# A change to a kernel

A Trainium2 kernel in Tile for eight cores. Each change is traced through the code before it is run; then its result is given, and at the end why.

## The inputs

From the reference program:

~~~python
kernel_name = 'mk_audio_tower_d1_tok_aud1d1024_r4_793f22'
~~~

The reference program's inputs, by name, type and shape, before any split over the cores:

~~~text
x: bfloat16 [16, 4000]
L0_tok_W_h: bfloat16 [512, 32]
L0_tok_b_h: bfloat16 [512]
L0_tok_W_o: bfloat16 [256, 512]
L0_tok_b_o: bfloat16 [256]
L0_tok_W_r: bfloat16 [256, 32]
L0_tok_b_r: bfloat16 [256]
L0_attn_W_dq: bfloat16 [256, 64]
L0_attn_W_uq: bfloat16 [64, 256]
L0_attn_W_dkv: bfloat16 [256, 64]
L0_attn_W_uk: bfloat16 [64, 256]
L0_attn_W_uv: bfloat16 [64, 256]
L0_attn_W_o: bfloat16 [256, 256]
L0_ffn_router_w: bfloat16 [256, 8]
L0_ffn_router_b: bfloat16 [8]
L0_ffn_w1: bfloat16 [8, 256, 1024]
L0_ffn_b1: bfloat16 [8, 1024]
L0_ffn_w2: bfloat16 [8, 1024, 256]
L0_ffn_b2: bfloat16 [8, 256]
~~~

## The kernel

This version passes the check below.

~~~python
import concourse.bass as bass
import concourse.tile as tile
from concourse import mybir
BF = mybir.dt.bfloat16
F32 = mybir.dt.float32
ACT = mybir.ActivationFunctionType
ALU = mybir.AluOpType
AX = mybir.AxisListType
MESH = ("core_a", "core_b", "hbm")
NEG = -1.0e30
def input_shard_spec():
    return {"x": (MESH, None)}
def kernel(tc, ins, outs):
    nc = tc.nc
    out = outs[0][:, :, :]
    T = 125
    W = {k.replace("L0_", ""): v[tuple(slice(None) for _ in v.shape)] for k, v in ins.items()}
    with tc.tile_pool(name="const", bufs=1) as cp, \
            tc.tile_pool(name="work", bufs=2) as wp, \
            tc.tile_pool(name="ps", bufs=3, space=bass.MemoryType.PSUM) as pp, \
            tc.tile_pool(name="pss", bufs=2, space=bass.MemoryType.PSUM) as sp:
        xin = cp.tile([T, 4, 16], BF, name="xin")
        nc.sync.dma_start(out=xin[:], in_=W["x"].flatten().rearrange("(t p f) -> p t f", t=4, p=T))
        wh_n = cp.tile([128, 4, 32], BF, name="wh_n")
        nc.scalar.dma_start(out=wh_n[:], in_=W["tok_W_h"].rearrange("(i p) f -> p i f", p=128))
        whT = cp.tile([34, 512], BF, name="whT")
        nc.sync.dma_start(out=whT[32:33, :], in_=W["tok_b_h"].unsqueeze(0))
        wo_n = cp.tile([128, 2, 512], BF, name="wo_n")
        nc.scalar.dma_start(out=wo_n[:], in_=W["tok_W_o"].rearrange("(i p) f -> p i f", p=128))
        wr_n = cp.tile([128, 2, 32], BF, name="wr_n")
        nc.sync.dma_start(out=wr_n[:], in_=W["tok_W_r"].rearrange("(i p) f -> p i f", p=128))
        wrT = cp.tile([34, 256], BF, name="wrT")
        nc.gpsimd.dma_start(out=wrT[32:33, :], in_=W["tok_b_o"].unsqueeze(0))
        nc.gpsimd.dma_start(out=wrT[33:34, :], in_=W["tok_b_r"].unsqueeze(0))
        wd = cp.tile([128, 2, 128], BF, name="wd")
        nc.sync.dma_start(out=wd[:, :, 0:64], in_=W["attn_W_dq"].rearrange("(c p) f -> p c f", p=128))
        nc.sync.dma_start(out=wd[:, :, 64:128], in_=W["attn_W_dkv"].rearrange("(c p) f -> p c f", p=128))
        wu = cp.tile([128, 256], BF, name="wu")
        nc.sync.dma_start(out=wu[0:64, :], in_=W["attn_W_uq"])
        nc.sync.dma_start(out=wu[64:128, :], in_=W["attn_W_uk"])
        wv = cp.tile([128, 256], BF, name="wv")
        nc.sync.dma_start(out=wv[64:128, :], in_=W["attn_W_uv"])
        wo2 = cp.tile([128, 2, 256], BF, name="wo2")
        nc.sync.dma_start(out=wo2[:], in_=W["attn_W_o"].rearrange("(c p) f -> p c f", p=128))
        rw = cp.tile([128, 2, 8], BF, name="rw")
        nc.sync.dma_start(out=rw[:], in_=W["ffn_router_w"].rearrange("(c p) f -> p c f", p=128))
        rb = cp.tile([128, 8], BF, name="rb")
        nc.sync.dma_start(out=rb[:], in_=W["ffn_router_b"].partition_broadcast(128))
        b1n = cp.tile([64, 128], BF, name="b1n")
        nc.sync.dma_start(out=b1n[:], in_=W["ffn_b1"].rearrange("e (i p) -> (e i) p", p=128))
        b2n = cp.tile([8, 256], BF, name="b2n")
        nc.sync.dma_start(out=b2n[:], in_=W["ffn_b2"])
        w1s, w2s = [], []
        for e in range(8):
            w1 = cp.tile([128, 2, 1024], BF, name=f"w1_{e}")
            nc.sync.dma_start(out=w1[:], in_=W["ffn_w1"][e].rearrange("(c p) f -> p c f", p=128))
            w2 = cp.tile([128, 8, 256], BF, name=f"w2_{e}")
            nc.sync.dma_start(out=w2[:], in_=W["ffn_w2"][e].rearrange("(c p) f -> p c f", p=128))
            w1s.append(w1)
            w2s.append(w2)
        ident = cp.tile([128, 128], BF, name="ident")
        nc.vector.memset(ident[:], 1.0)
        nc.gpsimd.affine_select(out=ident[:], in_=ident[:], pattern=[[-1, 128]], compare_op=ALU.is_equal,
                                fill=0.0, base=0, channel_multiplier=1)
        maskS = cp.tile([T, T], BF, name="maskS")
        nc.vector.memset(maskS[:], 0.0)
        nc.gpsimd.affine_select(out=maskS[:], in_=maskS[:], pattern=[[-1, T]], compare_op=ALU.is_ge,
                                fill=NEG, base=0, channel_multiplier=1)
        maskT = cp.tile([T, T], BF, name="maskT")
        nc.vector.memset(maskT[:], 0.0)
        nc.gpsimd.affine_select(out=maskT[:], in_=maskT[:], pattern=[[1, T]], compare_op=ALU.is_ge,
                                fill=NEG, base=0, channel_multiplier=-1)
        onecol = cp.tile([128, 4, 32], F32, name="onecol_src")
        nc.vector.memset(onecol[:], 0.0)
        nc.vector.memset(onecol[:, :, 16:17], 1.0)
        mpad = cp.tile([T, 4, 4, 128], BF, name="mpad")
        nc.gpsimd.memset(mpad[:], 0.0)
        vaug = cp.tile([T, 4, 16, 17], BF, name="vaug")
        nc.gpsimd.memset(vaug[:], 1.0)
        xcT = cp.tile([34, 500], BF, name="xcT")
        nc.vector.memset(xcT[:], 1.0)
        wuq = cp.tile([128, 4, 4, 32], BF, name="wuq")
        nc.gpsimd.memset(wuq[:], 0.0)
        indic = cp.tile([128, 1], F32, name="indic")
        indb = cp.tile([128, 128], BF, name="indb")
        nc.vector.tensor_mul(indb[:], ident[:], onecol[:].rearrange("p a b -> p (a b)"))
        nc.vector.tensor_reduce(out=indic[:], in_=indb[:], axis=AX.X, op=ALU.add)
        def psb(shape):
            return sp.tile(shape, BF, name="sm_bf", tag="sm")
        pt = psb([128, 512])
        for i in range(4):
            nc.tensor.transpose(pt[0:32, i * 128:(i + 1) * 128], wh_n[:, i, :], ident[:])
        nc.vector.tensor_copy(whT[0:32, :], pt[0:32, 0:512])
        pt = psb([128, 512])
        for t in range(4):
            nc.tensor.transpose(pt[0:16, t * T + 0: t * T + T] if (t * T) % 2 == 0 else pt[0:16, t * 128:t * 128 + T],
                                xin[:, t, :], ident[0:T, 0:T]) if False else \
                nc.tensor.transpose(pt[0:16, t * 128:t * 128 + T], xin[:, t, :], ident[0:T, 0:T])
        nc.vector.tensor_copy(xcT[0:16, :].rearrange("p (t q) -> p t q", t=4),
                              pt[0:16, :].rearrange("p (t q) -> p t q", t=4)[:, :, 0:T])
        pt = psb([128, 256])
        for i in range(2):
            nc.tensor.transpose(pt[0:32, i * 128:(i + 1) * 128], wr_n[:, i, :], ident[:])
        nc.vector.tensor_copy(wrT[0:32, :], pt[0:32, 0:256])
        woT = cp.tile([128, 4, 256], BF, name="woT")
        for i in range(2):
            pt = psb([128, 512])
            for c in range(4):
                nc.tensor.transpose(pt[:, c * 128:(c + 1) * 128], wo_n[:, i, c * 128:(c + 1) * 128], ident[:])
            nc.vector.tensor_copy(woT[:, :, i * 128:(i + 1) * 128], pt[:].rearrange("p (c f) -> p c f", c=4))
        nc.vector.tensor_copy(wuq[:, :, :, 0:16], wu[:].rearrange("p (g j d) -> p g j d", g=4, j=4))
        def after(later, earlier):
            tc.add_manual_dep(later.ins, earlier.ins.name,
                              mybir.DependencyInfo(mybir.DependencyClass.NoSync, mybir.DependencyReason.DATA),
                              reason="table order")
        nc.scalar.preload_act_table_set("silu_and_others")
        hidT = cp.tile([128, 4, 500], BF, name="hidT")
        for ip in range(2):
            ph = pp.tile([128, 2, 512], F32, name="big", tag="big")
            for i in range(2):
                c = ip * 2 + i
                nc.tensor.matmul(ph[:, i, 0:500], lhsT=whT[0:33, c * 128:(c + 1) * 128], rhs=xcT[0:33, :],
                                 start=True, stop=True)
            silu = nc.scalar.activation(hidT[:, ip * 2:ip * 2 + 2, :], ph[:, :, 0:500], ACT.Silu)
        table_exp = nc.scalar.preload_act_table_set("natural_log_exp_and_others")
        after(table_exp, silu)
        hs = cp.tile([T, 4, 256], F32, name="hs")
        xn = cp.tile([T, 4, 256], BF, name="xn")
        xnT = [cp.tile([128, 2, 250], BF, name=f"xnT{b}") for b in range(2)]
        epsc = cp.tile([128, 1], F32, name="epsc")
        nc.vector.memset(epsc[:], 1e-5)
        def act_copy(dst, src, bias=None):
            i = nc.scalar.activation(dst, src, ACT.Identity, bias=bias) if bias is not None else nc.scalar.copy(dst, src)
            after(i, table_exp)
            return i
        def layernorm(src, dst, dstT):
            st = wp.tile([T, 6], F32, name="st")
            nc.vector.bn_stats(st[:], src)
            mv = wp.tile([T, 2], F32, name="mv")
            nc.vector.bn_aggr(mv[:], st[:])
            lnv = wp.tile([T, 1], F32, name="lnv")
            after(nc.scalar.activation(lnv[:], mv[:, 1:2], ACT.Ln, bias=epsc[0:T, :]), table_exp)
            rstd = wp.tile([T, 1], F32, name="rstd")
            after(nc.scalar.activation(rstd[:], lnv[:], ACT.Exp, scale=-0.5), table_exp)
            nc.vector.tensor_scalar(dst, src, mv[:, 0:1], rstd[:], ALU.subtract, ALU.mult)
            pt = psb([128, 256])
            for c in range(2):
                nc.tensor.transpose(pt[:, c * 128:c * 128 + T], dst[:, c * 128:(c + 1) * 128], ident[0:T, 0:T])
            act_copy(dstT, pt[:].rearrange("p (c q) -> p c q", c=2)[:, :, 0:T])
        cT = [cp.tile([128, 250], BF, name=f"cT{b}") for b in range(2)]
        QT = [cp.tile([128, 4, 250], BF, name=f"QT{b}") for b in range(2)]
        KT = [cp.tile([128, 4, 250], BF, name=f"KT{b}") for b in range(2)]
        def front(b):
            for qt in range(2):
                t = 2 * b + qt
                ph = sp.tile([T, 256], F32, name="sm_h", tag="sm")
                for c in range(4):
                    nc.tensor.matmul(ph[:], lhsT=hidT[:, c, t * T:(t + 1) * T], rhs=woT[:, c, :], start=(c == 0), stop=False)
                nc.tensor.matmul(ph[:], lhsT=xcT[0:34, t * T:(t + 1) * T], rhs=wrT[0:34, :], start=False, stop=True)
                layernorm(ph[:], xn[:, t, :], xnT[b][:, :, qt * T:(qt + 1) * T])
                act_copy(hs[:, t, :], ph[:])
        def project(b):
            pc = sp.tile([128, 250], F32, name="sm_c", tag="sm")
            for c in range(2):
                nc.tensor.matmul(pc[:], lhsT=wd[:, c, :], rhs=xnT[b][:, c, :], start=(c == 0), stop=(c == 1))
            nc.vector.tensor_copy(cT[b][:], pc[:])
            pq = pp.tile([128, 2, 512], F32, name="big", tag="big")
            pk = pp.tile([128, 2, 512], F32, name="big", tag="big")
            for g in range(4):
                nc.tensor.matmul(pq[:, g // 2, (g % 2) * 250:(g % 2) * 250 + 250],
                                 lhsT=wuq[0:64, g].rearrange("p j d -> p (j d)"), rhs=cT[b][0:64, :],
                                 start=True, stop=True)
            for g in range(4):
                nc.tensor.matmul(pk[:, g // 2, (g % 2) * 250:(g % 2) * 250 + 250],
                                 lhsT=wuq[64:128, g].rearrange("p j d -> p (j d)"), rhs=cT[b][64:128, :],
                                 start=True, stop=True)
            nc.vector.tensor_copy(QT[b][:].rearrange("p (a g) q -> p a (g q)", a=2), pq[:, :, 0:500])
            act_copy(KT[b][:].rearrange("p (a g) q -> p a (g q)", a=2), pk[:, :, 0:500], bias=indic[:])
        def values(b):
            for qt in range(2):
                t = 2 * b + qt
                pv = sp.tile([T, 256], F32, name="sm_v", tag="sm")
                nc.tensor.matmul(pv[:], lhsT=cT[b][64:128, qt * T:(qt + 1) * T], rhs=wv[64:128, :], start=True, stop=True)
                act_copy(vaug[:, t, :, 0:16], pv[:].rearrange("p (h d) -> p h d", h=16))
        mview = mpad[:].rearrange("p t g (j r) -> p t j g r", r=32)
        x2n = cp.tile([T, 4, 256], BF, name="x2n")
        x2T = cp.tile([128, 2, 500], BF, name="x2T")
        def score_unit(ps, gs, jp, n, moff, mask, lhs, rhs):
            for jj in range(2):
                dst = ps[0:T, jj, 0:500].rearrange("p (g k) -> p g k", k=n)
                nc.tensor.matmul(dst[:, :, moff:moff + T], lhsT=ident[0:T, 0:T],
                                 rhs=mask[:].unsqueeze(1).to_broadcast([T, len(gs), T]),
                                 start=True, stop=False, skip_group_check=True)
            for gi, g in enumerate(gs):
                for jj in range(2):
                    j = jp * 2 + jj
                    nc.tensor.matmul(ps[0:T, jj, gi * n:(gi + 1) * n], lhsT=lhs(j, g), rhs=rhs(j, g),
                                     start=False, stop=True, skip_group_check=True)
        def max_units(b):
            for qt in range(2):
                t = 2 * b + qt
                nk = T if qt == 0 else 250
                for gs in ([[0, 1, 2, 3]] if qt == 0 else [[0, 1], [2, 3]]):
                    for jp in range(2):
                        ps = pp.tile([128, 2, 512], F32, name="big", tag="big")
                        score_unit(ps, gs, jp, nk, nk - T, maskS,
                                   lambda j, g: QT[b][32 * j:32 * j + 32, g, qt * T:(qt + 1) * T],
                                   lambda j, g: KT[b][32 * j:32 * j + 32, g, 0:nk])
                        nc.vector.tensor_reduce(
                            out=mview[:, t, 2 * jp:2 * jp + 2, gs[0]:gs[-1] + 1, 16],
                            in_=ps[0:T, :, 0:500].rearrange("p j (g k) -> p j g k", k=nk),
                            axis=AX.X, op=ALU.max, negate=True)
                        yield
                pm = sp.tile([128, 4, T], F32, name="sm_m", tag="sm")
                for g in range(4):
                    nc.tensor.matmul(pm[:, g, :], lhsT=mpad[:, t, g, :], rhs=ident[0:T, 0:T], start=True, stop=True)
                qsl = QT[b][:, :, qt * T:(qt + 1) * T]
                nc.vector.tensor_add(qsl, qsl, pm[:])
        PTs = [(cp.tile([T, 4, 4, 250], BF, name=f"PT0_{b}"), cp.tile([T, 4, 4, T], BF, name=f"PT1_{b}")) for b in range(2)]
        def prob_units(b):
            for kt in range(2):
                nq = 250 if kt == 0 else T
                q0 = 0 if kt == 0 else T
                for gs in ([[0, 1, 2, 3]] if kt == 1 else [[0, 1], [2, 3]]):
                    for jp in range(2):
                        ps = pp.tile([128, 2, 512], F32, name="big", tag="big")
                        score_unit(ps, gs, jp, nq, 0, maskT,
                                   lambda j, g: KT[b][32 * j:32 * j + 32, g, kt * T:(kt + 1) * T],
                                   lambda j, g: QT[b][32 * j:32 * j + 32, g, q0:q0 + nq])
                        after(nc.scalar.activation(
                            PTs[b][kt][:, gs[0]:gs[-1] + 1, 2 * jp:2 * jp + 2, :].rearrange("p g j q -> p j g q"),
                            ps[0:T, :, 0:500].rearrange("p j (g q) -> p j g q", q=nq), ACT.Exp, scale=0.25), table_exp)
                        yield
        def back(b):
            PT0, PT1 = PTs[b]
            for qt in range(2):
                t = 2 * b + qt
                po = sp.tile([T, 16, 17], F32, name="sm_o", tag="sm")
                for h in range(16):
                    g, j = h // 4, h % 4
                    nc.tensor.matmul(po[:, h, :], lhsT=PT0[:, g, j, qt * T:(qt + 1) * T], rhs=vaug[:, 2 * b, h, :],
                                     start=True, stop=(qt == 0))
                    if qt == 1:
                        nc.tensor.matmul(po[:, h, :], lhsT=PT1[:, g, j, :], rhs=vaug[:, 2 * b + 1, h, :],
                                         start=False, stop=True)
                rec = wp.tile([T, 16], F32, name="rec")
                nc.vector.reciprocal(rec[:], po[:, :, 16])
                on = wp.tile([T, 16, 16], BF, name="on")
                nc.vector.tensor_mul(on[:], po[:, :, 0:16], rec[:].unsqueeze(2).to_broadcast([T, 16, 16]))
                pt = psb([128, 256])
                onf = on[:].rearrange("p h d -> p (h d)")
                for c in range(2):
                    nc.tensor.transpose(pt[:, c * 128:c * 128 + T], onf[:, c * 128:(c + 1) * 128], ident[0:T, 0:T])
                oT = wp.tile([128, 2, T], BF, name="oT")
                nc.vector.tensor_copy(oT[:], pt[:].rearrange("p (c q) -> p c q", c=2)[:, :, 0:T])
                pr = sp.tile([T, 256], F32, name="sm_r", tag="sm")
                for c in range(2):
                    nc.tensor.matmul(pr[:], lhsT=oT[:, c, :], rhs=wo2[:, c, :], start=(c == 0), stop=(c == 1))
                nc.vector.tensor_add(hs[:, t, :], hs[:, t, :], pr[:])
                layernorm(hs[:, t, :], x2n[:, t, :], x2T[:, :, t * T:(t + 1) * T])
        front(0)
        project(0)
        front(1)
        for _ in max_units(0):
            pass
        project(1)
        values(0)
        values(1)
        m1, p0 = max_units(1), prob_units(0)
        for _ in range(6):
            next(m1, None)
            next(p0, None)
        list(m1)
        list(p0)
        for _ in prob_units(1):
            pass
        back(0)
        back(1)
        pl = sp.tile([T, 4, 8], F32, name="sm_l", tag="sm")
        for t in range(4):
            for c in range(2):
                nc.tensor.matmul(pl[:, t, :], lhsT=x2T[:, c, t * T:(t + 1) * T], rhs=rw[:, c, :], start=(c == 0), stop=(c == 1))
        lg = cp.tile([T, 4, 8], F32, name="lg")
        nc.vector.tensor_add(lg[:], pl[:], rb[0:T, :].unsqueeze(1).to_broadcast([T, 4, 8]))
        top = cp.tile([T, 4, 8], F32, name="top")
        for t in range(4):
            nc.vector.max(top[:, t, :], lg[:, t, :])
        ex = cp.tile([T, 4, 8], F32, name="ex")
        nc.vector.tensor_sub(ex[:], lg[:], top[:, :, 0:1].to_broadcast([T, 4, 8]))
        rexp = nc.scalar.activation(ex[:], ex[:], ACT.Exp)
        after(rexp, table_exp)
        table_gelu = nc.scalar.preload_act_table_set("gelu_and_others")
        after(table_gelu, rexp)
        den = cp.tile([T, 4], F32, name="den")
        nc.vector.tensor_reduce(out=den[:], in_=ex[:], axis=AX.X, op=ALU.add)
        nc.vector.reciprocal(den[:], den[:])
        gate = cp.tile([T, 4, 8], F32, name="gate")
        nc.vector.tensor_tensor(gate[:], lg[:], top[:, :, 1:2].to_broadcast([T, 4, 8]), ALU.is_ge)
        nc.vector.tensor_mul(gate[:], gate[:], ex[:])
        nc.vector.tensor_mul(gate[:], gate[:], den[:].unsqueeze(2).to_broadcast([T, 4, 8]))
        gateb = cp.tile([T, 4, 8], BF, name="gateb")
        nc.vector.tensor_copy(gateb[:], gate[:])
        pg = psb([128, 512])
        for t in range(4):
            nc.tensor.transpose(pg[0:8, t * 128:t * 128 + T], gateb[:, t, :], ident[0:T, 0:T])
        gT = cp.tile([8, 4, 128], BF, name="gT")
        nc.vector.tensor_copy(gT[:], pg[0:8, :].rearrange("p (t q) -> p t q", t=4)) if False else \
            nc.vector.tensor_copy(gT[:, :, 0:T], pg[0:8, :].rearrange("p (t q) -> p t q", t=4)[:, :, 0:T])
        for t in range(4):
            pb = sp.tile([T, 256], F32, name="sm_b", tag="sm")
            nc.tensor.matmul(pb[:], lhsT=gT[:, t, 0:T], rhs=b2n[:], start=True, stop=True)
            nc.vector.tensor_add(hs[:, t, :], hs[:, t, :], pb[:])
        pb1 = psb([128, 64])
        nc.tensor.transpose(pb1[:], b1n[:], ident[0:64, 0:64])
        b1 = cp.tile([128, 64], F32, name="b1")
        nc.vector.tensor_copy(b1[:], pb1[:])
        for e in range(8):
            hT = wp.tile([128, 8, 500], BF, name="hT")
            for fp in range(4):
                ph = pp.tile([128, 2, 512], F32, name="big", tag="big")
                for i in range(2):
                    f = fp * 2 + i
                    for c in range(2):
                        nc.tensor.matmul(ph[:, i, 0:500], lhsT=w1s[e][:, c, f * 128:(f + 1) * 128], rhs=x2T[:, c, :],
                                         start=(c == 0), stop=(c == 1))
                    after(nc.scalar.activation(hT[:, f, :], ph[:, i, 0:500], ACT.Gelu, bias=b1[:, e * 8 + f:e * 8 + f + 1]), table_gelu)
            for t in range(4):
                py = sp.tile([T, 256], F32, name="sm_y", tag="sm")
                for f in range(8):
                    nc.tensor.matmul(py[:], lhsT=hT[:, f, t * T:(t + 1) * T], rhs=w2s[e][:, f, :], start=(f == 0), stop=(f == 7))
                nc.vector.scalar_tensor_tensor(hs[:, t, :], py[:], gate[:, t, e:e + 1], hs[:, t, :], ALU.mult, ALU.add)
        mine = cp.tile([T, 4, 256], BF, name="mine")
        every = cp.tile([T, 8, 4, 256], BF, name="every")
        for t in range(4):
            nc.vector.tensor_copy(mine[:, t, :], hs[:, t, :])
        with tc.collective(replica_groups=[list(range(8))], shared_outs=[every[:]], sems=1) as cc:
            (recv,) = cc.sems
            inc = cc.remote_dma_broadcast_einops(every[:], mine[:], remote_sem=recv, repeat="R p t f -> S p R t f")
            cc.wait_inc(recv, inc, acquire=[every[:]])
        ov = out.flatten().rearrange("(r t p d) -> p r t d", r=8, t=4, p=T)
        nc.sync.dma_start(out=ov, in_=every[:])
~~~

## The check

Each version is built for the chip and then run in the instruction-level simulator with its race detector on. The run must end, and the outputs must be finite and agree with the reference within bounds. A version can fail by a data race, a semaphore race, a deadlock, NaN or inf, wrong values, a read of memory that it has not written, or a refusal by the build. The simulator fills memory that was never written with NaN and refuses most reads of bytes that still belong to an earlier tile. Tile gives a tile its slot at its first write; tiles of one tag take their slots in the order in which the code first writes them, while other ready work may be reordered; a deadlock over slots is found when the kernel is built.

## Change 1, to the kernel above

~~~diff
--- before.py
+++ after.py
@@ -40,8 +40,11 @@
         nc.sync.dma_start(out=wu[64:128, :], in_=W["attn_W_uk"])
         wv = cp.tile([128, 256], BF, name="wv")
         nc.sync.dma_start(out=wv[64:128, :], in_=W["attn_W_uv"])
-        wo2 = cp.tile([128, 2, 256], BF, name="wo2")
-        nc.sync.dma_start(out=wo2[:], in_=W["attn_W_o"].rearrange("(c p) f -> p c f", p=128))
+        wo2 = cp.tile([128, 4, 256], BF, name="wo2")
+        nc.gpsimd.memset(wo2[:], 0.0)
+        wo_src = W["attn_W_o"].rearrange("(g j d) f -> j d g f", g=4, j=4)
+        for j in range(4):
+            nc.sync.dma_start(out=wo2[32 * j:32 * j + 16, :, :], in_=wo_src[j])
         rw = cp.tile([128, 2, 8], BF, name="rw")
         nc.sync.dma_start(out=rw[:], in_=W["ffn_router_w"].rearrange("(c p) f -> p c f", p=128))
         rb = cp.tile([128, 8], BF, name="rb")
@@ -75,8 +78,10 @@
         nc.vector.memset(onecol[:, :, 16:17], 1.0)
         mpad = cp.tile([T, 4, 4, 128], BF, name="mpad")
         nc.gpsimd.memset(mpad[:], 0.0)
-        vaug = cp.tile([T, 4, 16, 17], BF, name="vaug")
-        nc.gpsimd.memset(vaug[:], 1.0)
+        vpad = cp.tile([T, 4, 16, 32], BF, name="vpad")
+        nc.gpsimd.memset(vpad[:], 0.0)
+        ones32 = cp.tile([T, 32], BF, name="ones32")
+        nc.vector.memset(ones32[:], 1.0)
         xcT = cp.tile([34, 500], BF, name="xcT")
         nc.vector.memset(xcT[:], 1.0)
         wuq = cp.tile([128, 4, 4, 32], BF, name="wuq")
@@ -93,9 +98,7 @@
         nc.vector.tensor_copy(whT[0:32, :], pt[0:32, 0:512])
         pt = psb([128, 512])
         for t in range(4):
-            nc.tensor.transpose(pt[0:16, t * T + 0: t * T + T] if (t * T) % 2 == 0 else pt[0:16, t * 128:t * 128 + T],
-                                xin[:, t, :], ident[0:T, 0:T]) if False else \
-                nc.tensor.transpose(pt[0:16, t * 128:t * 128 + T], xin[:, t, :], ident[0:T, 0:T])
+            nc.tensor.transpose(pt[0:16, t * 128:t * 128 + T], xin[:, t, :], ident[0:T, 0:T])
         nc.vector.tensor_copy(xcT[0:16, :].rearrange("p (t q) -> p t q", t=4),
                               pt[0:16, :].rearrange("p (t q) -> p t q", t=4)[:, :, 0:T])
         pt = psb([128, 256])
@@ -127,38 +130,37 @@
         hs = cp.tile([T, 4, 256], F32, name="hs")
         xn = cp.tile([T, 4, 256], BF, name="xn")
         xnT = [cp.tile([128, 2, 250], BF, name=f"xnT{b}") for b in range(2)]
-        epsc = cp.tile([128, 1], F32, name="epsc")
-        nc.vector.memset(epsc[:], 1e-5)
         def act_copy(dst, src, bias=None):
             i = nc.scalar.activation(dst, src, ACT.Identity, bias=bias) if bias is not None else nc.scalar.copy(dst, src)
             after(i, table_exp)
             return i
-        def layernorm(src, dst, dstT):
-            st = wp.tile([T, 6], F32, name="st")
-            nc.vector.bn_stats(st[:], src)
-            mv = wp.tile([T, 2], F32, name="mv")
-            nc.vector.bn_aggr(mv[:], st[:])
-            lnv = wp.tile([T, 1], F32, name="lnv")
-            after(nc.scalar.activation(lnv[:], mv[:, 1:2], ACT.Ln, bias=epsc[0:T, :]), table_exp)
-            rstd = wp.tile([T, 1], F32, name="rstd")
-            after(nc.scalar.activation(rstd[:], lnv[:], ACT.Exp, scale=-0.5), table_exp)
-            nc.vector.tensor_scalar(dst, src, mv[:, 0:1], rstd[:], ALU.subtract, ALU.mult)
-            pt = psb([128, 256])
-            for c in range(2):
-                nc.tensor.transpose(pt[:, c * 128:c * 128 + T], dst[:, c * 128:(c + 1) * 128], ident[0:T, 0:T])
-            act_copy(dstT, pt[:].rearrange("p (c q) -> p c q", c=2)[:, :, 0:T])
+        def layernorm(srcs, dst, dstT):
+            mv = wp.tile([T, 2, 2], F32, name="mv")
+            for i, src in enumerate(srcs):
+                st = wp.tile([T, 6], F32, name="st")
+                nc.vector.bn_stats(st[:], src)
+                nc.vector.bn_aggr(mv[:, i, :], st[:])
+            rstd = wp.tile([T, 2], F32, name="rstd")
+            nc.gpsimd.tensor_scalar(rstd[:], mv[:, :, 1], 1e-5, -0.5, ALU.add, ALU.pow)
+            pt = psb([128, 2, 2, 128])
+            for i, src in enumerate(srcs):
+                nc.vector.tensor_scalar(dst[:, i, :], src, mv[:, i, 0:1], rstd[:, i:i + 1], ALU.subtract, ALU.mult)
+                for c in range(2):
+                    nc.tensor.transpose(pt[:, c, i, 0:T], dst[:, i, c * 128:(c + 1) * 128], ident[0:T, 0:T])
+            act_copy(dstT.rearrange("p c (i q) -> p c i q", i=2), pt[:, :, :, 0:T])
         cT = [cp.tile([128, 250], BF, name=f"cT{b}") for b in range(2)]
         QT = [cp.tile([128, 4, 250], BF, name=f"QT{b}") for b in range(2)]
         KT = [cp.tile([128, 4, 250], BF, name=f"KT{b}") for b in range(2)]
         def front(b):
+            phs = []
             for qt in range(2):
                 t = 2 * b + qt
                 ph = sp.tile([T, 256], F32, name="sm_h", tag="sm")
                 for c in range(4):
                     nc.tensor.matmul(ph[:], lhsT=hidT[:, c, t * T:(t + 1) * T], rhs=woT[:, c, :], start=(c == 0), stop=False)
                 nc.tensor.matmul(ph[:], lhsT=xcT[0:34, t * T:(t + 1) * T], rhs=wrT[0:34, :], start=False, stop=True)
-                layernorm(ph[:], xn[:, t, :], xnT[b][:, :, qt * T:(qt + 1) * T])
                 act_copy(hs[:, t, :], ph[:])
+            layernorm([hs[:, 2 * b + i, :] for i in range(2)], xn[:, 2 * b:2 * b + 2, :], xnT[b][:, :, :])
         def project(b):
             pc = sp.tile([128, 250], F32, name="sm_c", tag="sm")
             for c in range(2):
@@ -181,7 +183,7 @@
                 t = 2 * b + qt
                 pv = sp.tile([T, 256], F32, name="sm_v", tag="sm")
                 nc.tensor.matmul(pv[:], lhsT=cT[b][64:128, qt * T:(qt + 1) * T], rhs=wv[64:128, :], start=True, stop=True)
-                act_copy(vaug[:, t, :, 0:16], pv[:].rearrange("p (h d) -> p h d", h=16))
+                act_copy(vpad[:, t, :, 0:16], pv[:].rearrange("p (h d) -> p h d", h=16))
         mview = mpad[:].rearrange("p t g (j r) -> p t j g r", r=32)
         x2n = cp.tile([T, 4, 256], BF, name="x2n")
         x2T = cp.tile([128, 2, 500], BF, name="x2T")
@@ -232,49 +234,55 @@
                             ps[0:T, :, 0:500].rearrange("p j (g q) -> p j g q", q=nq), ACT.Exp, scale=0.25), table_exp)
                         yield
         def back(b):
-            PT0, PT1 = PTs[b]
+            O = pp.tile([128, 2, 512], F32, name="big", tag="big")
+            S = pp.tile([128, 2, 512], F32, name="big", tag="big")
+            first = {}
+            for kt in range(2):
+                for g in range(4):
+                    c0 = (g % 2) * 250 + (125 if kt else 0)
+                    nq = T if kt else 250
+                    for dst, isv in ((O, True), (S, False)):
+                        for j in range(4):
+                            k = (isv, g // 2, j)
+                            i = nc.tensor.matmul(dst[32 * j:32 * j + 32, g // 2, c0:c0 + nq],
+                                                 lhsT=vpad[:, 2 * b + kt, 4 * g + j, :] if isv else ones32[:],
+                                                 rhs=PTs[b][kt][:, g, j, :], start=k not in first, stop=True,
+                                                 skip_group_check=True, tile_position=(0, 32 * j))
+                            if k in first:
+                                after(i, first[k])
+                            else:
+                                first[k] = i
+            oT = wp.tile([128, 4, 250], BF, name="oT")
+            rs = wp.tile([128, 4, 250], F32, name="rs")
+            for a in range(2):
+                nc.vector.reciprocal(rs[:, 2 * a:2 * a + 2, :], S[:, a, 0:500].rearrange("p (g q) -> p g q", g=2))
+                nc.vector.tensor_mul(oT[:, 2 * a:2 * a + 2, :], O[:, a, 0:500].rearrange("p (g q) -> p g q", g=2),
+                                     rs[:, 2 * a:2 * a + 2, :])
             for qt in range(2):
                 t = 2 * b + qt
-                po = sp.tile([T, 16, 17], F32, name="sm_o", tag="sm")
-                for h in range(16):
-                    g, j = h // 4, h % 4
-                    nc.tensor.matmul(po[:, h, :], lhsT=PT0[:, g, j, qt * T:(qt + 1) * T], rhs=vaug[:, 2 * b, h, :],
-                                     start=True, stop=(qt == 0))
-                    if qt == 1:
-                        nc.tensor.matmul(po[:, h, :], lhsT=PT1[:, g, j, :], rhs=vaug[:, 2 * b + 1, h, :],
-                                         start=False, stop=True)
-                rec = wp.tile([T, 16], F32, name="rec")
-                nc.vector.reciprocal(rec[:], po[:, :, 16])
-                on = wp.tile([T, 16, 16], BF, name="on")
-                nc.vector.tensor_mul(on[:], po[:, :, 0:16], rec[:].unsqueeze(2).to_broadcast([T, 16, 16]))
-                pt = psb([128, 256])
-                onf = on[:].rearrange("p h d -> p (h d)")
-                for c in range(2):
-                    nc.tensor.transpose(pt[:, c * 128:c * 128 + T], onf[:, c * 128:(c + 1) * 128], ident[0:T, 0:T])
-                oT = wp.tile([128, 2, T], BF, name="oT")
-                nc.vector.tensor_copy(oT[:], pt[:].rearrange("p (c q) -> p c q", c=2)[:, :, 0:T])
                 pr = sp.tile([T, 256], F32, name="sm_r", tag="sm")
-                for c in range(2):
-                    nc.tensor.matmul(pr[:], lhsT=oT[:, c, :], rhs=wo2[:, c, :], start=(c == 0), stop=(c == 1))
+                for g in range(4):
+                    nc.tensor.matmul(pr[:], lhsT=oT[:, g, qt * T:(qt + 1) * T], rhs=wo2[:, g, :], start=(g == 0), stop=(g == 3))
                 nc.vector.tensor_add(hs[:, t, :], hs[:, t, :], pr[:])
-                layernorm(hs[:, t, :], x2n[:, t, :], x2T[:, :, t * T:(t + 1) * T])
+            layernorm([hs[:, 2 * b + i, :] for i in range(2)], x2n[:, 2 * b:2 * b + 2, :],
+                      x2T[:, :, 2 * b * T:(2 * b + 2) * T])
         front(0)
         project(0)
-        front(1)
         for _ in max_units(0):
             pass
+        values(0)
+        front(1)
         project(1)
-        values(0)
-        values(1)
         m1, p0 = max_units(1), prob_units(0)
         for _ in range(6):
+            next(p0, None)
             next(m1, None)
-            next(p0, None)
+        list(p0)
         list(m1)
-        list(p0)
+        back(0)
+        values(1)
         for _ in prob_units(1):
             pass
-        back(0)
         back(1)
         pl = sp.tile([T, 4, 8], F32, name="sm_l", tag="sm")
         for t in range(4):
@@ -304,8 +312,7 @@
         for t in range(4):
             nc.tensor.transpose(pg[0:8, t * 128:t * 128 + T], gateb[:, t, :], ident[0:T, 0:T])
         gT = cp.tile([8, 4, 128], BF, name="gT")
-        nc.vector.tensor_copy(gT[:], pg[0:8, :].rearrange("p (t q) -> p t q", t=4)) if False else \
-            nc.vector.tensor_copy(gT[:, :, 0:T], pg[0:8, :].rearrange("p (t q) -> p t q", t=4)[:, :, 0:T])
+        nc.vector.tensor_copy(gT[:, :, 0:T], pg[0:8, :].rearrange("p (t q) -> p t q", t=4)[:, :, 0:T])
         for t in range(4):
             pb = sp.tile([T, 256], F32, name="sm_b", tag="sm")
             nc.tensor.matmul(pb[:], lhsT=gT[:, t, 0:T], rhs=b2n[:], start=True, stop=True)
~~~

### Trace

1. Hunks, in order:
   - `wo2` becomes `[128, 4, 256]`, zeroed by GpSimd and filled by four sync DMAs.
   - `vaug` is replaced by `vpad [T,4,16,32]` (zeros) and `ones32 [T,32]`.
   - The dead `if False` branches at the `xin` transpose and `gT` go.
   - `epsc` and the Ln/Exp path go. `layernorm` takes two sources, computes `rstd` on GpSimd with `ALU.pow`, and fills one `sm` tile `[128,2,2,128]`.
   - `front` copies both `ph` tiles to `hs` and then normalizes from `hs`.
   - `values` writes `vpad`.
   - `back` uses two `big` tiles, `O` and `S`, with column-tiled matmuls, plus `oT` and `rs` from `wp`.
   - The call order at the bottom changes.

2. `wo2`. The source view `"(g j d) f -> j d g f"` puts row 64g+16j+d at `wo_src[j][d, g]`. For j=0 the destination is partitions 0..15, for j=1 32..47, for j=3 96..111, each `[16,4,256]` on both sides. Row 32j+d, column g thus holds row d of head 4g+j. Partitions 32j+16..32j+31 keep the memset's zeros. The memset and the DMAs overlap as write after write on one tile, which Tile orders by its semaphores. The `wo2[:, g, :]` read is fully written.

3. `vpad`. `act_copy(vpad[:, t, :, 0:16], ...)` writes columns 0..15 of each head, and columns 16..31 stay zero from `nc.gpsimd.memset(vpad[:], 0.0)`. No reader of `vaug` or `epsc` remains: `back` names `vpad` and `ones32`, and `layernorm` uses the immediate 1e-5. Names close.

4. `layernorm` for b=0. `bn_stats` reads `hs[:, 0, :]` and then `hs[:, 1, :]`, both written by `act_copy(hs[:, t, :], ph[:])` earlier in `front`. `mv[:, i, :]` is `[T,2]`; both halves are written before `mv[:, :, 1]` is read. GpSimd reads and writes SBUF only, so no PSUM operand reaches it. (var + 1e-5)^-0.5 matches exp(-0.5·ln(var+eps)). The Trainium skill does not say whether GpSimd accepts `pow`; the argument order equals that of the existing VectorE `tensor_scalar`. Some build risk remains there.

5. The normalize step uses two fp32 pointer scalars, `mv[:, i, 0:1]` and `rstd[:, i:i + 1]`. They share a dtype, and all operands start at partition 0. In the transposes, `pt[:, c, i, 0:T]` starts at bf16 elements 0, 128, 256 and 384, and 125 is odd. The skill's PSUM page says an odd-count 2-byte transpose zeroes the half-word after the last element. That is column 125 of a 128-wide slot, and the copy reads `0:T` only. The transposes never accumulate, so clearing each other's bits does no harm. Destination `"p c (i q) -> p c i q"` is `[128,2,2,125]`, equal to the source. For b=1 the slice `x2T[:, :, 250:500]` splits the same way.

6. Slots of `sm` (two). `front` writes two `ph`, each read only by its `act_copy`, and then `pt`. Nothing holds a `ph` until `pt` is written, because statistics come from `hs`. In `back`: `pr`, `pr`, `pt`; each `pr` is freed by the add into `hs`, before `pt`'s transposes need it. No cycle arises. One `pt` is 1024 bytes, within a bank.

7. Slots of `big`: three tiles of two banks, plus two `sm` banks, make eight. `O` and `S` take two. Before `back(0)`, both generators are drained by `list(p0)` and `list(m1)`, and the units' tiles are released by their reduce or Exp. `O` and `S` depend on PTs and `vpad`, not on any later `big` tile. Their release needs only the reciprocal and multiply. No deadlock is visible.

8. Accumulation in `back`. Does a start flag destroy another group? Key k = (isv, g//2, j) is exactly tile × bank × quadrant.
   - First trip, kt=0, g=0: c0=0, nq=250; four starts on O at partitions 0, 32, 64 and 96 in bank 0, and four on S.
   - g=1: c0=250, columns 250..499, no start; bits were cleared by g=0's start, so it overwrites.
   - g=2 starts bank 1.
   - kt=1, g=0: c0=125, nq=125, adds onto columns 125..249.
   - Last, g=3: c0=375..499 in bank 1.

   By the PSUM page, `first_mm` clears the whole bank only on quadrants written, and M=32 writes one quadrant. So j=1's start leaves j=0's bits alone.

9. Could scheduling put g=1 before g=0's start, since their columns are disjoint? `after(i, first[k])` adds the edge from each non-start matmul to the start. kt=1 overlaps kt=0's columns, so it is ordered as well, and adding would commute anyway. Matmuls start and complete in program order on TensorE.

10. Can concurrent column tiles collide in a bank? All use row position 0 with K=125, so they are one row tile and four column tiles; the skill allows different column tiles into disjoint partitions of one bank. `tile_position=(0, 32 * j)` matches output start 32j. Operands start at partition 0, and `lhsT` is `[125,32]`. Legal by those rules.

11. Coverage: kt=0 writes columns 0..499 on all four quadrants of both banks, so `S[:, a, 0:500]` and `O[:, a, 0:500]` hold no NaN fill. `S` replicates the sum of exponentials over 32 partitions. It is positive, as the row-max subtraction is unchanged. Rows 16..31 of `O` are zero, giving 0. The reciprocal has one PSUM input; the multiply has one PSUM and one SBUF input. Legal.

12. The output projection: `oT[:, g, qt*T:...]` against `wo2[:, g, :]`, start at g=0, stop at g=3, sums heads 4g+j. `vpad[:, 2b+kt, 4g+j]` and PT `[g, j]` use the same head numbering. Values agree.

13. Call order. `values(0)` needs `cT[0]` from `project(0)`. `front(1)` then `project(1)` precede `max_units(1)`. `prob_units(0)` follows the completed `max_units(0)`, which updates `QT[0]`. Each generator yields six units, and the trailing `list(m1)` runs the last `pm` add. `values(1)` precedes `back(1)`. Every read follows its write in code order.

14. Activation tables: Ln is gone, Exp and copies remain after `table_exp`; `table_gelu` follows `rexp`, which depends on all of `x2T`. Space grows by a few KiB plus `oT` and `rs` at 2×6000 bytes, on a total below 208 KiB.

15. Weighing: no fault stands. The riskiest new access is the shared-bank accumulation in `O` and `S`, closed by `start=k not in first` with `after(i, first[k])`. The residue is builder acceptance of `pow` on GpSimd and of `tile_position`. The forecast is a pass.

Verdict before the run: it passes the check (chance of passing: 82 in 100).

### Result

The version was refused by the build.

~~~text
AssertionError: tensor_scalar on nc.gpsimd: op0=add and op1=pow must each be one of bypass, add, subtract, mult, max, min, is_equal, is_gt, is_ge, is_le, is_lt, the Pool engine's TENSOR_SCALAR op set (neuron-cc: NCC_IXCG966 "Instruction engine check failed (Pool)"; a bit-vector op pair is a Vector-engine-only form there, NCC_IBIR766). not_equal and the bit-vector ops run on nc.vector.tensor_scalar; divide, pow, mod and abs_max on neither engine's tensor_scalar
~~~

## Trying a fix

The build stops in `nc.gpsimd.tensor_scalar` because `op1=pow` is outside the Pool engine's TENSOR_SCALAR op set; `op0=add` is inside it. The line is `nc.gpsimd.tensor_scalar(rstd[:], mv[:, :, 1], 1e-5, -0.5, ALU.add, ALU.pow)` in the new `layernorm`, first reached in `front(0)`. Steps 4 and 15 listed this only as a risk. The message also bars `pow` from `nc.vector.tensor_scalar`, so a move to VectorE would be refused as well, and no other printed line uses `pow`. A repair must supply (var + 1e-5)^-0.5 by another route. ScalarE can form exp(-0.5 * ln(var + 1e-5)) with the `natural_log_exp_and_others` set already loaded by `table_exp`, as the passing kernel did. That brings `epsc` back as the bias, while both columns of `mv[:, :, 1]` still go through one pair of instructions.

~~~diff
--- before.py
+++ after.py
@@ -135,4 +135,6 @@
             after(i, table_exp)
             return i
+        epsc = cp.tile([128, 1], F32, name="epsc")
+        nc.vector.memset(epsc[:], 1e-5)
         def layernorm(srcs, dst, dstT):
             mv = wp.tile([T, 2, 2], F32, name="mv")
@@ -142,5 +144,7 @@
                 nc.vector.bn_aggr(mv[:, i, :], st[:])
             rstd = wp.tile([T, 2], F32, name="rstd")
-            nc.gpsimd.tensor_scalar(rstd[:], mv[:, :, 1], 1e-5, -0.5, ALU.add, ALU.pow)
+            lnv = wp.tile([T, 2], F32, name="lnv")
+            after(nc.scalar.activation(lnv[:], mv[:, :, 1], ACT.Ln, bias=epsc[0:T, :]), table_exp)
+            after(nc.scalar.activation(rstd[:], lnv[:], ACT.Exp, scale=-0.5), table_exp)
             pt = psb([128, 2, 2, 128])
             for i, src in enumerate(srcs):
~~~

No `pow` remains, and the Ln and Exp pair takes the form that passed before, widened from one column to two. Both follow `table_exp`, and `rexp` depends on their results through `x2T`, so they precede `table_gelu`. The added tiles hold a few bytes per partition, and no PSUM slot changes. The remaining risk is a second fault that the refusal hid, chiefly in the column-tiled matmuls of `back` with `tile_position` and shared banks. A pass is likely. Chance of passing: 81 in 100.

The patched version passed the check.

The run confirms that the refusal is gone and that the rest of change 1 builds and passes as one piece; no hunk was tested alone, and the patched version was not run on a chip. The patch cures the fault for the check. It gives up the move of `rstd` off ScalarE and brings back `epsc`, `ACT.Ln` and `ACT.Exp`, but keeps one pair of them for two sources. No other printed line needs mending.

## Why change 1 failed

The rule comes from the message: an op must be allowed for the instruction form and engine that issue it, and a `tensor_scalar` has no power op on GpSimd or VectorE. Shapes, memory spaces and schedule play no part. Before the change, `layernorm` took the root through `ACT.Ln` and `ACT.Exp` on ScalarE, and its one `tensor_scalar` used only `ALU.subtract` and `ALU.mult`, so the question never arose.

On a chip. The build refuses this version, so no program exists and nothing reaches a chip.

The trace in hindsight. Step 4 went wrong in its weighing. It reached the line, left open whether GpSimd accepts `pow`, and then leaned on "the argument order equals that of the existing VectorE `tensor_scalar`". That comparison proves nothing about the operator: the existing call uses `ALU.subtract, ALU.mult`. No `pow` appears anywhere in the passing kernel. A new operator, in an instruction form that the passing kernel issues only on VectorE, therefore had no precedent in the printed code. The code could show that absence; the op list itself is printed only in the message.

Step 15 named "builder acceptance of `pow` on GpSimd" as residue, yet ranked the accumulation in `O` and `S` as the riskiest access. The open question should have outranked that closed one, and the step's "no fault stands" is false.

Step 12 names heads 4g+j, which recounts correctly. Steps 7 to 11 concern the slots and matmuls of the new `back`, which the refusal left untested in the failing version. The patched version leaves that code as it is, and it passed.

To carry over. When a change moves arithmetic into a `tensor_scalar`, on GpSimd or on VectorE, check each ALU op against the ops allowed for that engine and that instruction form; matching argument order with another call, or legal memory spaces, does not show that the op exists there.
